# A change to a kernel

A Trainium2 kernel in raw Bass. Each change is traced through the code before it is run; then its result is given, and at the end why.

## The inputs

From the reference program:

~~~python
kernel_name = 'mk_adaln_d2_jaxref_r8_ba14d4'
~~~

The reference program's inputs, by name, type and shape:

~~~text
L0_attn_x: float32 [32, 256, 128]
L0_attn_Wq: float32 [128, 128]
L0_attn_Wk: float32 [128, 128]
L0_attn_Wv: float32 [128, 128]
L0_attn_Wo: float32 [128, 128]
L0_attn_ln_g: float32 [128]
L0_attn_ln_b: float32 [128]
L0_attn_head_scales: float32 [8]
L0_attn_head_dirs: float32 [8, 3]
L0_ffn_gate_w: bfloat16 [32, 128]
L0_ffn_bias: float32 [32]
L0_ffn_W1: bfloat16 [32, 128, 64]
L0_ffn_W3: bfloat16 [32, 128, 64]
L0_ffn_W2: bfloat16 [32, 64, 128]
L0_ffn_sw1: bfloat16 [64, 128]
L0_ffn_sw3: bfloat16 [64, 128]
L0_ffn_sw2: bfloat16 [128, 64]
L0_c: float32 [32, 128]
L0_wmod: float32 [128, 768]
L1_attn_Wk: float32 [128, 128]
L1_attn_bk: float32 [128]
L1_attn_Wq: float32 [128, 128]
L1_attn_bq: float32 [128]
L1_attn_Wv: float32 [128, 128]
L1_attn_bv: float32 [128]
L1_attn_Wbeta: float32 [16, 128]
L1_attn_bbeta: float32 [16]
L1_attn_conv_k: float32 [128, 4]
L1_attn_conv_q: float32 [128, 4]
L1_attn_conv_v: float32 [128, 4]
L1_attn_rms_w: float32 [8]
L1_attn_Wout: float32 [128, 128]
L1_attn_bout: float32 [128]
L1_ffn_norm_scale: float32 [128]
L1_ffn_w_router: float32 [8, 128]
L1_ffn_w_up: float32 [8, 704, 128]
L1_ffn_w_down: float32 [8, 128, 352]
L1_c: float32 [32, 128]
L1_wmod: float32 [128, 768]
~~~

## The kernel

This version passes the check below. Parts that the changes do not touch are left out, as marked.

~~~python
from contextlib import ExitStack
import numpy as np
import concourse.bass as bass
from concourse import mybir
F32 = mybir.dt.float32
BF16 = mybir.dt.bfloat16
U32 = mybir.dt.uint32
ALU = mybir.AluOpType
ACT = mybir.ActivationFunctionType
AX = mybir.AxisListType
B, T, D = 32, 256, 128
N = B * T
# ... lines 13 to 18 left out
GROUPS, PER = 2, 4
SLOT = 32
KB = T // SLOT
# ... lines 22 to 25 left out
H1, DH1, CONV = 16, 8, 4
# ... lines 27 to 30 left out
def constants():
    p = np.arange(128)
    quad, slot = p // SLOT, p % SLOT
# ... lines 34 to 45 left out
    f["own_in_pair"] = (quad % 2)[:, None] == np.arange(2)[None, :]
# ... lines 47 to 55 left out
    h = p // DH1
# ... lines 57 to 62 left out
    f["less_own"] = -1.0 * (p[:, None] % DH1 == np.arange(DH1)[None, :])
    t = np.arange(1, T + 1, dtype=np.float64)
    f["step"] = np.broadcast_to(t, (128, T))
    f["of_key"] = (quad % 2 == 0)[:, None]
    f["of_query"] = (quad % 2 == 1)[:, None]
# ... lines 68 to 85 left out
def table_columns(tables):
    at, out = 0, {}
    for k, v in tables.items():
        out[k] = (at, at + v.shape[1])
        at += v.shape[1]
    return out, at
# ... lines 92 to 96 left out
class Scope(ExitStack):
# ... lines 98 to 101 left out
    def sb(self, name, shape, dt=F32):
        return self.enter_context(self.nc.sbuf_tensor(f"{self.name}_{name}", shape, dt))
    def ps(self, name, shape=(128, 512), dt=F32):
        return self.enter_context(self.nc.psum_tensor(f"{self.name}_{name}", list(shape), dt))
    def sems(self, names, tag=""):
        made = {n: self.nc.alloc_semaphore(f"{self.name}_{n}{tag}") for n in names.split()}
        self.taken += made.values()
        return Named(made)
# ... lines 110 to 122 left out
def refine_roots(nc, dve, y, t, v, made, at):
    if at:
        dve.wait_ge(made, at)
    nc.vector.scalar_tensor_tensor(t, y, Rstd.CUBE, y, ALU.mult, ALU.mult).then_inc(made, 1)
    dve.wait_ge(made, at + 1)
    nc.vector.tensor_tensor(t, t, v, ALU.mult).then_inc(made, 1)
    dve.wait_ge(made, at + 2)
    nc.vector.scalar_tensor_tensor(t, t, -1.25 / Rstd.CUBE, t, ALU.add, ALU.mult).then_inc(made, 1)
    dve.wait_ge(made, at + 3)
    nc.vector.scalar_tensor_tensor(y, t, 1.875, y, ALU.add, ALU.mult).then_inc(made, 1)
    dve.wait_ge(made, at + 4)
    nc.vector.scalar_tensor_tensor(t, y, -0.5, y, ALU.mult, ALU.mult).then_inc(made, 1)
    dve.wait_ge(made, at + 5)
    nc.vector.tensor_tensor(t, t, v, ALU.mult).then_inc(made, 1)
    dve.wait_ge(made, at + 6)
# ... lines 138 to 142 left out
def load_phase(nc, dram, g):
# ... lines 144 to 146 left out
    with Scope(nc, "load") as s:
# ... lines 148 to 169 left out
        c = s.sems("ln_in stats moments v guess newton shift c_in wmod0_in wmod1_in tables_in tables_bf_in silu_done"
                   " mod_done mod_read abs_done sign_done sign_scaled mod_ready")
        k = [s.sems("rows_in0 rows_in1 rows_in2 rows_in3 unit by_channel modulated by_token unit2 by_channel2 xn x_turned passed", par) for par in range(PAR)]
# ... lines 173 to 175 left out
        both = range(PAR)
# ... lines 177 to 200 left out
        def _(pe):
# ... lines 202 to 223 left out
            def tokens(i):
                for par in both:
# ... lines 226 to 231 left out
                    last.then_inc(k[par].by_token, 1)
# ... lines 233 to 258 left out
        def _(act):
            def modulate(i):
                for par in both:
                    act.wait_ge(k[par].by_channel, i + 1)
                    if i > 2:
                        act.wait_ge(k[par].by_token, i - 2)
# ... lines 265 to 271 left out
            def norm2(i):
                run = i + 1
                act.wait_ge(c.shift, run + 1)
                for par in both:
                    act.wait_ge(k[par].by_token, i + 1)
# ... lines 277 to 300 left out
        def _(dve):
# ... lines 302 to 307 left out
            def token_stats(i):
                for par in both:
                    dve.wait_ge(k[par].by_token, i + 1)
# ... lines 311 to 402 left out
WIDE = tuple(T - SLOT * n for n in range(KB))
GEO_A, GEO_B, GEO_C = ((0, 0), (1, 256), (7, 480)), ((2, 0), (3, 192), (4, 352)), ((5, 256), (6, 352))
GEO_AT = {**{n: c for n, c in GEO_A}, **{n: 512 + c for n, c in GEO_B}, **{n: 992 + c - 256 for n, c in GEO_C}}
A, B_, C = 3, 4, 5
NU = 5
PAIRS, HALF = PER // 2, 2 * SLOT
PAIR_OFF = [SLOT * (2 * (n // 2) * (n // 2 + 1) + n % 2 * (2 * (n // 2) + 2)) for n in range(KB + 1)]
def attention_phase(nc, dram, g):
    with Scope(nc, "attn") as s:
# ... lines 412 to 421 left out
        v_rows = s.sb("v_rows", [128, KB, GROUPS, DH0])
# ... lines 423 to 433 left out
        scaled = s.sb("scaled", [128, PAIRS * 2, KB, DH0])
# ... lines 435 to 438 left out
        q_rows_ps, k_wide_ps = (s.ps(name) for name in ("q_rows", "k_wide"))
        O = s.ps("out", (128, PAIRS, 2 * T))
        k = s.sems("w_in cleared signed ones share_ready qk_made v_made rows_made crossed sines straight qk_ready q_diag v_turned"
                   " v_diag keys_copied key_diag ran_max moving"
                   " att_turned att_weighed geo_weighed recip coef scaled combined out_turned mixed_turned out_made gated"
                   " x_done")
        by_unit = [s.sems("made max_read exped", n) for n in range(NU + 1)]
# ... lines 446 to 449 left out
        both = range(GROUPS)
# ... lines 451 to 466 left out
        def _(pe):
# ... lines 468 to 548 left out
            def mix(b):
                pe.wait_ge(k.v_turned, min(b + 2, B))
                pe.wait_ge(k.mixed_turned, b + 1)
                nc.tensor.matmul(k_wide_ps[:, T:2 * T], wo[:, :], ao[:, :], start=True, stop=True).then_inc(k.out_made, 1)
# ... lines 553 to 560 left out
            for b in range(B):
# ... lines 562 to 565 left out
                geo(b, par, A, GEO_A)
# ... lines 567 to 581 left out
        def _(act):
            act.wait_ge(k.cleared, 3)
            def geo_exps(b, u, parts):
# ... lines 585 to 588 left out
                at, size = GEO_AT[parts[0][0]], sum(WIDE[n] for n, _ in parts)
                nc.scalar.activation(p_geo[:, :, at:at + size], S[:, :, c:c + size], ACT.Exp).then_inc(by_unit[u].exped, 1)
# ... lines 591 to 605 left out
            def gate(b):
                act.wait_ge(k.out_made, b + 1)
                act.wait_ge(k.x_done, b)
                nc.scalar.activation(gated[:, :], k_wide_ps[:, T:2 * T], ACT.Copy, scale=g.mod[:, 0, 2, bass.ds(b, 1)])\
# ... lines 610 to 613 left out
            for b in range(B):
                att_exps(b, 2)
                geo_exps(b, C, GEO_C)
                geo_exps(b, A, GEO_A)
# ... lines 618 to 627 left out
        def _(dve):
            def front_qk(b):
# ... lines 630 to 632 left out
                cos = g.t("rope")[:, 0:T][:, None, :].to_broadcast([128, 2, T])
                nc.vector.tensor_tensor(straight[:, :, :], two(q_rows_ps[:, :]), cos, ALU.mult).then_inc(k.straight, 1)
            def front_v(b):
                dve.wait_ge(k.v_made, b + 1)
                dve.wait_ge(k.v_diag, GROUPS * b)
                nc.vector.transpose(v_rows[:, :, :, :].rearrange("p n g d -> p (n g d)"), k_wide_ps[:, 0:T]).then_inc(k.v_turned, 1)
# ... lines 639 to 672 left out
            def turn_mixed(b):
                dve.wait_ge(k.combined, b + 1)
                dve.wait_ge(k.out_made, b)
# ... lines 676 to 720 left out
        def _(pool):
            def diagonal(out, rows, mask, heads, size):
                return nc.gpsimd.tensor_tensor(out, rows[:, :, None, :].to_broadcast([128, KB, heads, size]),
                                               mask[:, None, :, None].to_broadcast([128, KB, heads, size]), ALU.mult)
            def combine(b):
                pool.wait_ge(k.recip, b + 1)
                nc.gpsimd.tensor_tensor(coef[:, :, :], coef[:, :, :],
                                        share[:, :, :].rearrange("p o s -> p (o s)")[:, :, None].to_broadcast([128, 2 * PAIRS, KB]),
# ... lines 729 to 731 left out
                nc.gpsimd.tensor_tensor(scaled[:, :, :, :].rearrange("p o n d -> p (o n) d"),
                                        oT[:, :, :, 0:DH0].rearrange("p o n d -> p (o n) d"),
                                        coef[:, :, :].rearrange("p o n -> p (o n)")[:, :, None].to_broadcast([128, 2 * PAIRS * KB, DH0]),
                                        ALU.mult).then_inc(k.scaled, 1)
                pool.wait_ge(k.scaled, b + 1)
                if b > 0:
                    pool.wait_ge(k.mixed_turned, b)
                kinds = scaled[:, :, :, :].rearrange("p (o s) n d -> p o s n d", s=2)
                nc.gpsimd.tensor_tensor(aoT[:, :, :, :].rearrange("p n o d -> p o n d"), kinds[:, :, 0], kinds[:, :, 1], ALU.add)\
                    .then_inc(k.combined, 1)
            def rotate(b, par):
                pool.wait_ge(k.crossed, b + 1)
                sin = g.t("rope")[:, T:2 * T][:, None, :].to_broadcast([128, 2, T])
# ... lines 745 to 753 left out
            def spread_values(b):
                pool.wait_ge(k.v_turned, b + 1)
                pool.wait_ge(k.geo_weighed, b)
                for gr in both:
                    diagonal(v_diag[:, gr, :, :, 0:DH0], v_rows[:, :, gr, :], g.t("own_in_pair"), 2, DH0).then_inc(k.v_diag, 1)
# ... lines 759 to 800 left out
    def __call__(self, ins, wait=True):
# ... lines 802 to 808 left out
TILES = CH // 128
ROW = D + E0
def route_phase(nc, dram, g):
# ... lines 812 to 817 left out
    with Scope(nc, "route") as s:
# ... lines 819 to 822 left out
        before = s.sb("before", [128, 128], BF16)
# ... lines 824 to 845 left out
        place = s.sb("place", [128, SIDE, E0])
# ... lines 847 to 857 left out
        c = s.sems("w_in experts_in zeroed consts cleared zero_out centered squared var var_turned v guess newton inv unit modulated"
                   " logits turned score rows_read route mask placed counted owned slot spread off by_slot slots_added"
                   " slots_done held tail by_slot_rest")
        rows_out = [s.sems("rows_out", n).rows_out for n in range(2)]
# ... lines 862 to 871 left out
        def _(sp):
            sp.dma_start(gate_w[:, :], dram["gate_w"]).then_inc(c.w_in, 16)
            sp.dma_start(bias[:, :], dram["gate_bias"].to_broadcast([128, E0])).then_inc(c.w_in, 16)
            for held, name in ((g.sw_bf[:, :, :], "sw13"), (g.sw2_bf[:, :], "sw2"), (g.w13_bf[:, :, :], "w13"), (g.w2_bf[:, :, :], "w2")):
                sp.dma_start(held, dram[name]).then_inc(c.experts_in, 16)
            sp.wait_ge(c.zeroed, 1)
# ... lines 878 to 962 left out
        def _(act):
# ... lines 964 to 980 left out
            def copy_rows(i):
# ... lines 982 to 984 left out
                nc.scalar.activation(rows[:, i % 2, :, 0:D], var[:, :].rearrange("p (j c) -> p j c", c=D), ACT.Copy).then_inc(c.rows_read, 1)
            def weigh(i):
                at = i % 2
# ... lines 988 to 990 left out
                nc.scalar.activation(by_expert[:, at, 1], by_expert[:, at, 0], ACT.Copy, scale=g.t("row_no")[:, 0:1])
                for j in range(SIDE):
                    last = nc.scalar.activation(by_expert[:, at, 2, j * K0:(j + 1) * K0], by_expert[:, at, 0, j * K0:(j + 1) * K0],
                                                ACT.Copy, scale=float(i * SIDE + j))
# ... lines 995 to 1030 left out
        def _(dve):
            nc.vector.memset(zero[:, :], 0.0).then_inc(c.zeroed, 1)
# ... lines 1033 to 1035 left out
            nc.vector.tensor_copy(before[:, :], g.t("before")).then_inc(c.consts, 1)
# ... lines 1037 to 1041 left out
            def norm(i):
# ... lines 1043 to 1056 left out
                nc.vector.transpose(inv[:, :].rearrange("p (n i) -> p n i", i=SLOT),
                                    root_y[:, :, None].to_broadcast([128, PAR * RC, SLOT])).then_inc(c.inv, 1)
# ... lines 1059 to 1062 left out
            def choose(i):
                then = Chain(dve, c.route, STEPS, i)
                dve.wait_ge(c.score, i + 1)
                then(nc.vector.tensor_tensor(biased[:, :, :], score[:, i % 2], bias[:, None, :].to_broadcast([128, SIDE, E0]), ALU.add))
# ... lines 1067 to 1078 left out
                then(nc.vector.tensor_tensor(by_expert[:, i % 2, 0],
                                             g.t("iota")[:, None, 0:E0].to_broadcast([128, CHOICES, E0]),
                                             chosen[:, :, :].rearrange("p j c -> p (j c)")[:, :, None].to_broadcast([128, CHOICES, E0]),
# ... lines 1082 to 1094 left out
                then(nc.vector.tensor_tensor(rows[:, i % 2, :, D:ROW], gates[:, :, :], total[:, :, None].to_broadcast([128, SIDE, E0]), ALU.mult))
                then(nc.vector.tensor_copy(seen[:, :], total[:, 0:1]))
            def rank(i):
                dve.wait_ge(c.mask, i + 1)
                nc.vector.tensor_tensor(place[:, :, :], counts[:, 0:SIDE * E0].rearrange("p (j e) -> p j e", e=E0),
                                        base[:, None, :].to_broadcast([128, SIDE, E0]), ALU.add).then_inc(c.placed, 1)
                dve.wait_ge(c.placed, i + 1)
                nc.vector.tensor_tensor(base[:, :], base[:, :], counts[:, SIDE * E0:WIDTH], ALU.add).then_inc(c.counted, 1)
                nc.vector.tensor_tensor(own[:, :, :, :], onehots(i), place[:, :, None, :].to_broadcast([128, SIDE, K0, E0]),
# ... lines 1104 to 1134 left out
def experts_phase(nc, dram, g):
    LAST = E0 // PAR - 1
    AHEAD = 8
    with Scope(nc, "exp") as s:
# ... lines 1139 to 1153 left out
        c = s.sems("sw_ready w13 w2 turned x_copied up gate hid down y up_s gate_s hid_s shared x_done added0 added1")
        gathered = [s.sems("gathered", n).gathered for n in range(LAST + 1)]
# ... lines 1156 to 1177 left out
        def _(pe):
# ... lines 1179 to 1185 left out
            def make_up(i):
# ... lines 1187 to 1189 left out
                for half in range(2):
                    for par in range(PAR):
                        at = (half * PAR + par) * 128
                        last = nc.tensor.matmul(up[i % 2][0:I0, at:at + 128], w13[:, i * PAR + par, half * I0:(half + 1) * I0],
# ... lines 1194 to 1227 left out
        def _(act):
            def copy_x(i):
                act.wait_ge(c.turned, i + 1)
                act.wait_ge(c.up, i)
                nc.scalar.activation(xgT[:, :, :].rearrange("p n t -> p (n t)"), turned[:, 0:PAR * 128], ACT.Copy).then_inc(c.x_copied, 1)
# ... lines 1233 to 1241 left out
            nc.scalar.activation(sw2[:, :], g.sw2_bf[:, :], ACT.Copy).then_inc(c.sw_ready, 1)
            nc.scalar.activation(w2[:, :, :], g.w2_bf[:, :, :], ACT.Copy).then_inc(c.w2, 1)
# ... lines 1244 to 1287 left out
GT = 8
def project_phase(nc, dram, g):
# ... lines 1290 to 1294 left out
    with Scope(nc, "proj") as s:
        w = s.sb("w", [128, 3, 128])
        wb = s.sb("wb", [128, H1])
        wb_wide = s.sb("wb_wide", [128, H1, DH1])
# ... lines 1299 to 1322 left out
        c = s.sems("w_in wide zeroed picks stats moments norm_v own guess newton shift length inv_made scale_made"
                   " tap_sum v_ready")
        k = [s.sems("rows_even rows_odd summed turned x_added x_even x_odd by_token unit by_channel modulated made0 made1 made2 made3"
# ... lines 1326 to 1330 left out
        both = range(PAR)
        halves = range(BPC)
        kept = (g.xT, g.qT, g.xnT)
# ... lines 1334 to 1337 left out
        def row_parts(i, par):
            return [x[:, cols(i, par)].rearrange("p (r c) -> p r c", c=D) for x in (g.bT, g.qT)]
# ... lines 1340 to 1349 left out
        def _(sp):
# ... lines 1351 to 1360 left out
            sp.dma_start(v_taps[:, :, :].rearrange("p k c -> p (k c)"), dram["v_taps"].to_broadcast([128, CONV * 128]))\
# ... lines 1362 to 1376 left out
        def _(pe):
# ... lines 1378 to 1385 left out
            def back(i):
                for par in both:
# ... lines 1388 to 1391 left out
                    last.then_inc(k[par].by_token, 1)
# ... lines 1393 to 1479 left out
        def _(act):
            def norm(i):
                act.wait_ge(c.shift, i + 1)
                for par in both:
                    act.wait_ge(k[par].by_token, i + 1)
# ... lines 1485 to 1536 left out
            def step(i):
                if i == 0:
                    act.wait_ge(c.zeroed, 2)
# ... lines 1540 to 1556 left out
        def _(dve):
            nc.vector.memset(pad[:, :, :, :, :, 0:LEAD].rearrange("p a b n j t -> p (a b n j) t"), 0.0).then_inc(c.zeroed, 1)
            nc.vector.memset(h3[:, :, :, :, 0:LEAD].rearrange("p a b j t -> p (a b j) t"), 0.0).then_inc(c.zeroed, 1)
            def prepare():
                dve.wait_ge(c.w_in, 80)
                nc.vector.tensor_copy(wb_wide[:, :, :], wb[:, :, None].to_broadcast([128, H1, DH1])).then_inc(c.wide, 1)
                nc.vector.tensor_tensor(last_bias[:, :], bias[:, 0:3], taps[:, :, LEAD], ALU.mult).then_inc(c.wide, 1)
                nc.vector.tensor_tensor(w_v[:, :, :], w[:, 2, :][:, None, :].to_broadcast([128, CONV, 128]), v_taps[:, :, :], ALU.mult)\
# ... lines 1565 to 1584 left out
            def statistics(i):
                for par in both:
                    dve.wait_ge(k[par].by_token, i + 1)
# ... lines 1588 to 1666 left out
        def _(pool):
            def sum_rows(i):
                for par in both:
                    pool.wait_ge((k[par].rows_even, k[par].rows_odd)[i % 2], 32 * (i // 2 + 1))
                    one, other = row_parts(i, par)
                    nc.gpsimd.tensor_tensor(one, one, other, ALU.add).then_inc(k[par].summed, 1)
            def fix(i):
                for par in both:
                    pool.wait_ge(k[par].kept_v, i + 1)
                    if i == 0:
                        pool.wait_ge(c.v_ready, 2)
                    v = g.vT[:, cols(i, par)].rearrange("p (b t) -> p b t", t=T)[:, :, 0:LEAD]
                    nc.gpsimd.tensor_tensor(v, v, v_fix[:, None, :].to_broadcast([128, BPC, LEAD]), ALU.add).then_inc(k[par].fixed, 1)
            def rates_of_keys(i):
                for par in both:
                    pool.wait_ge(k[par].k_done, i + 1)
                    pool.wait_ge(k[par].v_done, i + 1)
                    rate = g.bT[:, cols(i, par)]
                    nc.gpsimd.tensor_tensor(rate, g.kT[:, cols(i, par)], rate, ALU.mult)\
                        .then_inc(k[par].b_done, 1)
            def values(i):
                for par in both:
                    pool.wait_ge(k[par].silu, i + 1)
                    pool.wait_ge(k[par].rate, i + 1)
                    v = g.vT[:, cols(i, par)]
                    nc.gpsimd.tensor_tensor(v, v, g.bT[:, cols(i, par)], ALU.mult).then_inc(k[par].v_done, 1)
            def weights():
                nc.gpsimd.tensor_scalar(inv_scale[:, :], g.t("step"), 1.0, 0.5, ALU.add, ALU.mult).then_inc(c.scale_made, 1)
                pool.wait_ge(c.scale_made, 1)
                nc.gpsimd.tensor_tensor(inv_scale[:, :], inv_scale[:, :], g.t("step"), ALU.mult).then_inc(c.scale_made, 1)
                pool.wait_ge(c.scale_made, 2)
                nc.gpsimd.tensor_scalar(inv_scale[:, :], inv_scale[:, :], g.t("of_query"), g.t("of_key"), ALU.mult, ALU.add)\
                    .then_inc(c.scale_made, 1)
            def quiet(i):
                if there(i):
                    for par in both:
                        pool.wait_ge(k[par].conv1, LEAD * (i + 1))
                else:
                    pool.wait_ge(c.inv_made, i)
            def step(i):
                if i == -2:
                    sum_rows(0)
                    weights()
                    for half in halves:
                        nc.gpsimd.tensor_scalar(pick[:, half, :].rearrange("p (h d) -> p h d", d=DH1),
                                                g.t("by_head")[:, :, None].to_broadcast([128, HEADS, DH1]),
                                                g.t("of_half")[:, half:half + 1], None, ALU.mult).then_inc(c.picks, 1)
                if i >= 0:
                    quiet(i)
                if there(i - 1):
                    values(i - 1)
                if there(i):
                    fix(i)
                if there(i - 1):
                    rates_of_keys(i - 1)
                if 1 <= i + 3 <= LAST:
                    sum_rows(i + 3)
            rounds(step)
def delta_phase(nc, dram, g):
    COLS = B * DH1
    HALF = B // 2
    PAIRS = T // 2
    BODY = 2 * GT
    BODIES = T // BODY
    QUAD = 4
    QUADS = T // QUAD
    CHUNKS = 8
    RING = 8
    AHEAD = 3
    LATER = 5
    PRE = PAIRS // CHUNKS
    with Scope(nc, "delta") as s:
        W = s.sb("W", [128, RING, DH1, B])
        sW = s.sb("sW", [128, RING, COLS])
        A = s.sb("A", [128, 8, COLS])
        m1 = s.sb("m1", [128, 2, 2, DH1, HALF])
        m3 = s.sb("m3", [128, 2, QUAD, DH1, B])
        v_own = s.sb("v_own", [128, AHEAD, DH1, GT, B])
        v_rows = s.sb("v_rows", [128, 2, GT, B])
        prod = s.sb("prod", [128, 2, B, PRE])
        k_rows, q_rows = (prod[:, n].rearrange("p b n -> p (b n)").rearrange("p (g t b) -> p g t b", g=2, b=B) for n in range(2))
# ... lines 1748 to 1760 stand in the diff
            flat = m3[:, chunk % 2].rearrange("p t d b -> p (t d b)")[:, n * B * PRE:(n + 1) * B * PRE]
            return flat.rearrange("p (b n) -> p b n", b=B)
        def some(h):
            return slice(h * HALF, (h + 1) * HALF)
        def corrections(h, n):
            return u[h][n][:, 0:COLS]
        def changes(h, n):
            return u[h][n][:, COLS:2 * COLS].rearrange("p (t d b) -> p t d b", t=2, d=DH1)
        def overlap(chunk):
            return u[chunk % 2][chunk // 2 % 2][:, :]
        def bodies(eng, body):
            body(0)
            for i in range(1, BODIES - 1):
                body(i)
            body(BODIES - 1)
        def late(i, n):
            return not isinstance(i, int) or n > 0
        @block.tensor
        def _(pe):
            for chunk in range(CHUNKS):
                pe.wait_ge(k.product, chunk + 1)
                if chunk >= 4:
                    pe.wait_ge(k.cut, 2 * (chunk - 3))
                nc.tensor.matmul(overlap(chunk), g.t("same_head"), prod[:, chunk % 2].rearrange("p b n -> p (b n)"),
                                 start=True, stop=True).then_inc(k.overlap, 1)
            pe.wait_ge(k.pairs_ready, CHUNKS)
            def values(i, pp, h):
                group = 2 * i + pp // 4
                if pp % 4 == 0 and h == 0:
                    pe.wait_ge(k.v_in, group + 1)
                moving = v_own[:, group % AHEAD, :, 2 * (pp % 4):2 * (pp % 4) + 2, some(h)].rearrange("p d t b -> p t d b")
                nc.tensor.matmul(corrections(h, pp % 2), g.t("same_head"), moving, start=True, stop=False)
            def correct(i, pp, h):
                pe.wait_ge(by_half[h].m1, 8 * i + pp + 1)
                nc.tensor.matmul(corrections(h, pp % 2), g.t("same_head"), m1[:, h].rearrange("p t d b -> p (t d b)"),
                                 start=False, stop=True).then_inc(by_half[h].u, 1)
            def outputs(quad, parity):
                pe.wait_ge(k.m3, quad + 1)
                pe.wait_ge(k.m3_last, quad + 1)
                if late(quad, quad - 1):
                    pe.wait_ge(k.evac, quad - 1)
                for half in range(2):
                    for j in range(4):
                        last = nc.tensor.matmul(out_ps[parity][SLOT * j:SLOT * j + SLOT, 0:QUAD * B], g.t(f"head_sum{half}"),
# ... lines 1805 to 1825 stand in the diff
        @block.scalar
        def _(act):
            def rates(i, group):
                if late(i, 2 * i + group - 1):
                    for h in range(2):
                        act.wait_ge(by_half[h].m1, 4 * (2 * i + group - 1))
                first = BODY * i + GT * group
                nc.scalar.activation(b_ps[group % 2][:, 0:GT * B].rearrange("p (t b) -> p t b", b=B),
                                     by_token(g.bT, first, GT), ACT.Copy).then_inc(k.b_in, 1)
            def rows_of_values(group):
                if group > 1:
                    act.wait_ge(k.v_in, group - 1)
                nc.scalar.activation(v_rows[:, group % 2], by_token(g.vT, GT * group, GT), ACT.Copy).then_inc(k.v_rows, 1)
            def rows_of_keys(group):
                if group > 1:
                    for h in range(2):
                        act.wait_ge(by_half[h].m2, 4 * (group - 1))
                nc.scalar.activation(k_rows[:, group % 2], by_token(g.kT, GT * group, GT), ACT.Copy).then_inc(k.k_rows, 1)
# ... lines 1844 to 1851 stand in the diff
                    if group >= AHEAD:
                        for h in range(2):
                            act.wait_ge(by_half[h].u, 4 * (group - AHEAD + 1))
                ins = nc.scalar.activation(v_own[:, group % AHEAD, d], v_rows[:, group % 2], ACT.Copy,
                                           scale=g.t("less_own")[:, d:d + 1])
                if d == DH1 - 1:
                    ins.then_inc(k.v_in, 1)
            def scale(step):
                act.wait_ge(by_half[1].W, step + 1)
                if step % 4 == 0 and step >= RING:
                    act.wait_ge(k.A, step - 4)
                nc.scalar.activation(sW[:, step % RING, :], W[:, step % RING].rearrange("p d b -> p (d b)"), ACT.Copy,
                                     scale=g.t("step")[:, bass.ds(step, 1)]).then_inc(k.scaled, 1)
            def evacuate(quad, parity):
                act.wait_ge(k.out_made, quad + 1)
                nc.scalar.activation(by_token(g.vT, QUAD * quad, QUAD),
                                     out_ps[parity][:, 0:QUAD * B].rearrange("p (t b) -> p t b", b=B), ACT.Copy)\
                    .then_inc(k.evac, 1)
            act.wait_ge(k.pairs_ready, 1)
            rates(0, 0)
            rows_of_values(0)
            rows_of_values(1)
            for group in range(AHEAD - 1):
                for d in range(DH1):
                    own_values(group, d)
            rows_of_values(AHEAD - 1)
            act.wait_ge(k.pairs_ready, CHUNKS)
            rows_of_keys(0)
            rows_of_queries(0)
            act.wait_ge(k.zeroed, 3)
            def body(i):
                for pp in range(8):
                    pair = 8 * i + pp
# ... lines 1885 to 1890 stand in the diff
                        for d in range(2 * place, 2 * place + 2):
                            own_values(group + AHEAD - 1, d)
                    if place == 3 and group + AHEAD < T // GT:
                        rows_of_values(group + AHEAD)
                    if pair > 0:
                        scale(2 * pair - 2)
                        scale(2 * pair - 1)
                    if place == 3 and group + 1 < T // GT:
                        rows_of_queries(group + 1)
                    if pp % 2 == 1 and pair >= LATER + 2:
                        evacuate((pair - LATER - 2) // 2, (pair - LATER - 2) // 2 % 2)
            bodies(act, body)
            scale(T - 2)
            scale(T - 1)
            for quad in range(QUADS - 3, QUADS):
                evacuate(quad, quad % 2)
        @block.vector
        def _(dve):
            nc.vector.memset(W[:, RING - 1], 0.0).then_inc(k.zeroed, 1)
            nc.vector.memset(A[:, 7], 0.0).then_inc(k.zeroed, 1)
            nc.vector.memset(prod[:, 0, 0, 0:1], 0.0).then_inc(k.zeroed, 1)
            for chunk in range(CHUNKS):
                dve.wait_ge(k.overlap, chunk + 1)
                c = overlap(chunk).rearrange("p (b n) -> p b n", b=B)
                for n, x in enumerate((g.bT, g.vT)):
                    nc.vector.tensor_tensor(part(chunk, n), c, of_pairs(x, chunk, 0), ALU.mult).then_inc(k.cut, 1)
                for n, x in enumerate((g.bT, g.vT)):
                    dve.wait_ge(k.cut, 2 * chunk + n + 1)
                    ins = nc.vector.tensor_tensor(of_pairs(x, chunk, 1), of_pairs(x, chunk, 1), part(chunk, n),
                                                  ALU.subtract)
                ins.then_inc(k.pairs_ready, 1)
            dve.wait_ge(k.zeroed, 3)
            def product(i, pp, h):
                pair = 8 * i + pp
                if pp % 4 == 0 and h == 0:
                    dve.wait_ge(k.b_in, 2 * i + pp // 4 + 1)
                if late(i, pair):
                    dve.wait_ge(by_half[h].W, 2 * pair)
                state = W[:, (2 * pp - 1) % RING, :, some(h)][:, None, :, :].to_broadcast([128, 2, DH1, HALF])
                rate = b_ps[pp // 4][:, 2 * (pp % 4) * B:(2 * (pp % 4) + 2) * B].rearrange("p (t b) -> p t b", b=B)
                nc.vector.tensor_tensor(m1[:, h], state, rate[:, :, None, some(h)].to_broadcast([128, 2, DH1, HALF]),
                                        ALU.mult).then_inc(by_half[h].m1, 1)
            def change(i, pp, h):
                pair = 8 * i + pp
                dve.wait_ge(by_half[h].u, pair + 1)
                if pp % 4 == 0 and h == 0:
                    dve.wait_ge(k.k_rows, pair // 4 + 1)
                key = k_rows[:, pair // 4 % 2, 2 * (pp % 4):2 * (pp % 4) + 2, some(h)][:, :, None, :].to_broadcast([128, 2, DH1, HALF])
                nc.vector.tensor_tensor(changes(h, pp % 2), corrections(h, pp % 2).rearrange("p (t d b) -> p t d b", t=2, d=DH1),
                                        key, ALU.mult).then_inc(by_half[h].m2, 1)
            def update(i, pp, h, n):
                pair = 8 * i + pp
                step = 2 * pair + n
                if n == 0:
                    dve.wait_ge(by_half[h].m2, pair + 1)
                if late(i, step):
                    dve.wait_ge(by_half[h].W, step)
                if step % 4 == 0 and h == 0 and step >= RING:
                    dve.wait_ge(k.scaled, step - 4)
                t = 2 * pp + n
                nc.vector.tensor_tensor(W[:, t % RING, :, some(h)], W[:, (t - 1) % RING, :, some(h)],
                                        changes(h, pp % 2)[:, n], ALU.subtract).then_inc(by_half[h].W, 1)
            def last_of_quad(quad):
                dve.wait_ge(k.A, QUAD * (quad + 1))
# ... lines 1955 to 1963 stand in the diff
            def body(i):
                for pp in range(8):
                    pair = 8 * i + pp
                    before = (i, pp - 1) if pp else (i - 1, 7)
                    following = (i, pp + 1) if pp < 7 else (i + 1, 0)
                    change(i, pp, 0)
                    if late(i, pair):
                        update(*before, 1, 1)
                    update(i, pp, 0, 0)
                    product(i, pp, 1)
                    update(i, pp, 0, 1)
                    if not (isinstance(i, int) and pair == PAIRS - 1):
                        product(*following, 0)
                    if pair >= 4 and pair % 2 == 0:
                        last_of_quad((pair - 4) // 2)
                    change(i, pp, 1)
                    update(i, pp, 1, 0)
            bodies(dve, body)
            update(BODIES - 1, 7, 1, 1)
            for quad in range(QUADS - 2, QUADS):
                last_of_quad(quad)
        @block.gpsimd
        def _(pool):
            for chunk in range(CHUNKS):
                if chunk == 0:
                    pool.wait_ge(k.zeroed, 3)
                if chunk >= 2:
                    pool.wait_ge(k.overlap, chunk - 1)
                nc.gpsimd.tensor_tensor(prod[:, chunk % 2], of_pairs(g.bT, chunk, 1), of_pairs(g.kT, chunk, 0), ALU.mult)\
                    .then_inc(k.product, 1)
            def body(i):
                for t in range(BODY):
                    step = BODY * i + t
                    pool.wait_ge(k.scaled, step + 1)
                    if late(i, step):
                        pool.wait_ge(k.A, step)
                    if late(i, (step - t % 4) // 4 if isinstance(i, int) else 1) and t % 4 == 0:
                        pool.wait_ge(k.m3, 4 * i + t // 4)
                    if t % QUAD == QUAD - 1 and 4 * i + t // QUAD > 1:
                        pool.wait_ge(k.m3_last, 4 * i + t // QUAD - 1)
                    nc.gpsimd.tensor_tensor(A[:, t % 8], A[:, (t - 1) % 8], sW[:, t % RING], ALU.add).then_inc(k.A, 1)
                    if t % QUAD == QUAD - 1:
                        quad = 4 * i + t // QUAD
                        pool.wait_ge(k.A, step)
                        if late(i, quad - 1):
                            pool.wait_ge(k.out_made, quad - 1)
                        if quad % 2 == 0:
                            pool.wait_ge(k.q_rows, quad // 2 + 1)
                        first = t // QUAD % 2 * QUAD
                        sums = A[:, first:first + QUAD - 1].rearrange("p t (d b) -> p t d b", d=DH1)
                        query = q_rows[:, quad // 2 % 2, first:first + QUAD - 1][:, :, None, :].to_broadcast([128, QUAD - 1, DH1, B])
                        nc.gpsimd.tensor_tensor(m3[:, t // QUAD % 2, 0:QUAD - 1], sums, query, ALU.mult).then_inc(k.m3, 1)
            bodies(pool, body)
def mix_phase(nc, dram, g):
    I32 = mybir.dt.int32
    HEADS = H1
    SIDE = PAR * TILES
    ROOT = Rstd.STEPS
    RMS, NORM, HEAD = slice(0, SIDE), slice(SIDE, 2 * SIDE), slice(2 * SIDE, 2 * SIDE + SIDE * HEADS)
    ROUTE = 17
    MASKED = 14
    FAR = -3.0e38
    LAST = NCH // PAR - 1
    PIECES = 4
    FLIGHT = 3
    with Scope(nc, "mix") as s:
        w_out = s.sb("w_out", [128, D])
        router = s.sb("router", [128, E1])
        per_channel = s.sb("per_channel", [128, 3])
        sq = s.sb("sq", [128, 2, PAR, CH])
        stats = s.sb("stats", [128, SIDE, 6])
        moments = s.sb("moments", [128, SIDE, 2])
        root_v = s.sb("root_v", [128, HEAD.stop])
        root_y = s.sb("root_y", [128, 2, HEAD.stop])
        root_t = s.sb("root_t", [128, HEAD.stop])
        shift = s.sb("shift", [128, 2, SIDE])
        inv_t = s.sb("inv_t", [128, 128])
        pick = s.sb("pick", [128, SIDE, 128])
        on = s.sb("on", [128, PAR, CH])
        mixed = s.sb("mixed", [128, PAR, CH])
# ... lines 2044 to 2058 left out
        before = s.sb("before", [128, 128], BF16)
# ... lines 2060 to 2068 left out
        less = s.sb("less", [128, SIDE, E1 + K1])
        ex = s.sb("ex", [128, SIDE, E1 + K1])
        total = s.sb("total", [128, SIDE])
        place = s.sb("place", [128, SIDE, E1])
# ... lines 2073 to 2082 left out
        c = s.sems("w_in w_ready x_first x_rest up_in up_scaled down_in consts picks region filled spare_in fills_in table ids_made"
                   " heads heads_read row_sums sums_read norm_v guess newton shift stats moments narrow narrow_out"
                   " logits scored route mask placed counted owned ranked exp named slots")
        k = [s.sems("sq0 wide on out_made mixed x_added by_token unit by_channel modulated sq2 turned rows_read skipped",
                    par) for par in range(PAR)]
        sent = list(s.sems("sent0 sent1 sent2").values())
        block = s.block(drain=False)
        cols = lambda i, par: bass.ds(i * (PAR * CH) + par * CH, CH)
        both = range(PAR)
# ... lines 2092 to 2112 left out
        def _(pe):
# ... lines 2114 to 2141 left out
            def project_out(i, par):
                pe.wait_ge(k[par].on, i + 1)
                nc.tensor.matmul(mid[par][:, :], w_out[:, :], on[:, par, :], start=True, stop=True).then_inc(k[par].out_made, 1)
            def back(i):
                for par in both:
# ... lines 2147 to 2152 left out
                    last.then_inc(k[par].by_token, 1)
# ... lines 2154 to 2224 left out
        def _(act):
# ... lines 2226 to 2230 left out
            def narrow(i):
# ... lines 2232 to 2235 left out
                nc.scalar.activation(inv_t[:, :], narrow_ps, ACT.Copy).then_inc(c.narrow_out, 1)
            def norm(i):
                act.wait_ge(c.shift, i + 1)
                for par in both:
                    act.wait_ge(k[par].by_token, i + 1)
# ... lines 2241 to 2248 left out
            def add_bias(i, par):
                act.wait_ge(k[par].out_made, i + 1)
# ... lines 2251 to 2271 left out
            def copy_rows(i, par):
# ... lines 2273 to 2278 left out
                for r in range(TILES):
                    j = par * TILES + r
                    last = nc.scalar.activation(rows[:, i % 2, par, r, :, 0:D],
                                                rowt[par][:, None, 128 * r:128 * r + 128].to_broadcast([128, K1, D]),
                                                ACT.Copy, scale=root_y[:, (i + 1) % 2, j:j + 1])
                last.then_inc(k[par].rows_read, 1)
            def exps(i):
                act.wait_ge(c.route, ROUTE * i + MASKED)
                nc.scalar.activation(ex[:, :, :], less[:, :, :], ACT.Exp).then_inc(c.exp, 1)
            def scale_up(n):
# ... lines 2289 to 2291 left out
                nc.scalar.activation(some, some, ACT.Copy, scale=per_channel[:, 2:3]).then_inc(c.up_scaled, 1)
# ... lines 2293 to 2323 left out
        def _(dve):
            nc.vector.tensor_copy(before[:, :], g.t("before")).then_inc(c.consts, 1)
# ... lines 2326 to 2330 left out
            def roots(run, heads, norm, rms):
# ... lines 2332 to 2344 left out
                if heads is not None:
                    dve.wait_ge(c.heads, heads + 1)
                    nc.vector.tensor_scalar(root_v[:, HEAD], head_sums, 1.0 / DH1, RMS_EPS, ALU.mult, ALU.add)\
# ... lines 2348 to 2365 left out
            def scale_heads(i):
                for par in both:
                    dve.wait_ge(k[par].wide, i + 1)
                    if i > 0:
                        dve.wait_ge(k[par].out_made, i)
# ... lines 2371 to 2381 left out
            def statistics(i):
                for par in both:
                    dve.wait_ge(k[par].by_token, i + 1)
# ... lines 2385 to 2391 left out
            def skip(i):
                for par in both:
                    dve.wait_ge(k[par].modulated, i + 1)
                    dve.wait_ge(k[par].by_token, i + 1)
# ... lines 2396 to 2401 left out
            def choose(i):
# ... lines 2403 to 2405 left out
                nc.vector.tensor_tensor(score[:, :, :], logits.rearrange("p (j e) -> p j e", e=E1),
                                        root_y[:, (i + 1) % 2, RMS][:, :, None].to_broadcast([128, SIDE, E1]), ALU.mult).then_inc(c.scored, 1)
                dve.wait_ge(c.scored, i + 1)
                def first_best(scores, n):
                    then(nc.vector.tensor_reduce(best[:, :, n], scores[:, :, :], AX.X, ALU.max))
                    then(nc.vector.tensor_tensor(tied[:, :, :], scores[:, :, :], best[:, :, n:n + 1].to_broadcast([128, SIDE, E1]),
                                                 ALU.is_equal))
                    then(nc.vector.tensor_tensor(tied[:, :, :], tied[:, :, :], from_end[:, None, :].to_broadcast([128, SIDE, E1]),
                                                 ALU.mult))
                    if n == 0:
                        if i > 0:
                            dve.wait_ge(c.exp, i)
                        then(nc.vector.tensor_tensor(less[:, :, 0:E1], scores[:, :, :], best[:, :, 0:1].to_broadcast([128, SIDE, E1]),
                                                     ALU.subtract), wait=False)
                    then(nc.vector.tensor_reduce(first[:, :], tied[:, :, :], AX.X, ALU.max))
                    then(nc.vector.tensor_tensor(onehot[:, :, n, :], tied[:, :, :], first[:, :, None].to_broadcast([128, SIDE, E1]),
# ... lines 2422 to 2425 left out
                then(nc.vector.tensor_tensor(less[:, :, E1:E1 + K1], best[:, :, :], best[:, :, 0:1].to_broadcast([128, SIDE, K1]),
# ... lines 2427 to 2432 left out
            def rank(i):
# ... lines 2434 to 2436 left out
                nc.vector.tensor_tensor(place[:, :, :], counts[:, 0:SIDE * E1].rearrange("p (j e) -> p j e", e=E1),
                                        base[:, None, :].to_broadcast([128, SIDE, E1]), ALU.add).then_inc(c.placed, 1)
                dve.wait_ge(c.placed, i + 1)
                nc.vector.tensor_tensor(base[:, :], base[:, :], counts[:, SIDE * E1:(SIDE + 1) * E1], ALU.add).then_inc(c.counted, 1)
                nc.vector.tensor_tensor(own[:, :, :, :], onehot[:, :, :, :], place[:, :, None, :].to_broadcast([128, SIDE, K1, E1]),
# ... lines 2442 to 2446 left out
            def share(i, then):
# ... lines 2448 to 2453 left out
                then(nc.vector.tensor_tensor(shares, ex[:, :, E1:E1 + K1], total[:, :, None].to_broadcast([128, SIDE, K1]), ALU.mult))
            def tile_table():
# ... lines 2456 to 2464 left out
                table(nc.vector.tensor_tensor(past[:, :, :], g.t("iota")[:, :, None].to_broadcast([128, TILES1, E1]),
                                              ends[:, None, :].to_broadcast([128, TILES1, E1]), ALU.is_ge))
                table(nc.vector.tensor_reduce(of_tile[:, :], past[:, :, :], AX.X, ALU.add))
                table(nc.vector.tensor_scalar(g.tile_expert[:, :], of_tile[:, :], E1 - 1.0, None, ALU.min), wait=False)
                table(nc.vector.tensor_tensor(past[:, :, :], past[:, :, :], jump[:, None, :].to_broadcast([128, TILES1, E1]), ALU.mult))
# ... lines 2470 to 2504 left out
        def _(pool):
# ... lines 2506 to 2518 left out
            def send(i):
# ... lines 2520 to 2531 left out
                for par in both:
                    pool.wait_ge(k[par].rows_read, i + 1)
                    for j in range(TILES):
                        for n in range(K1):
                            at = (first + par * TILES + j) * K1 + n
                            if at >= FLIGHT:
                                pool.wait_ge(sent[at % FLIGHT], 16 * (at // FLIGHT))
                            nc.gpsimd.indirect_dma_start(g.rows1, bass.IndirectOffsetOnAxis(slot[:, at:at + 1], 0),
                                                         rows[:, i % 2, par, j, n, :], None).then_inc(sent[at % FLIGHT], 16)
# ... lines 2541 to 2545 left out
def ffn_phase(nc, dram, g):
# ... lines 2547 to 2550 left out
    WIDE = P * 128
    with Scope(nc, "ffn") as s:
# ... lines 2553 to 2559 left out
        ring = [s.sems("loaded sent", n) for n in range(RING)]
        padded = s.sems("padded").padded
        k = [s.sems("w_val w_gate turned x_copied gate val sg hid down y", par) for par in range(2)]
# ... lines 2563 to 2620 left out
        def _(act):
            def copy_x(n):
# ... lines 2623 to 2626 left out
                nc.scalar.activation(xgT[:, n % 4, :], x_ps[par][:, 0:128], ACT.Copy).then_inc(k[par].x_copied, 1)
            def bring_gate(n):
# ... lines 2629 to 2631 left out
                nc.scalar.activation(w_up[:, n % 4, 1, 0:HID], g.w_up[:, bass.ds(e * 2 + 1, 1), :].rearrange("c o h -> c (o h)"),
                                     ACT.Copy).then_inc(k[n % 2].w_gate, 1)
# ... lines 2634 to 2680 left out
def combine_phase(nc, dram, g, out):
    DEEP = 4
    with Scope(nc, "comb") as s:
# ... lines 2684 to 2689 left out
        k = s.sems("mixed turned y back copied")
        rows_in = list(s.sems("in0 in1 in2 in3").values())
        sent = list(s.sems("out0 out1 out2 out3").values())
# ... lines 2693 to 2726 left out
        def _(act):
            for c in range(NCH):
# ... lines 2729 to 2731 left out
                nc.scalar.activation(done[:, c % DEEP].rearrange("p r c -> p (r c)"), by_row[c % 2][:, :], ACT.Copy).then_inc(k.copied, 1)
# ... lines 2733 to 2760 left out
def launch_arrays(inputs):
# ... lines 2762 to 2764 left out
    out["tables"] = np.concatenate(list(f.values()), 1)
    out["tables_bf"] = np.concatenate(list(bf.values()), 1)
# ... lines 2767 to 2778 left out
    for gr in range(GROUPS):
        for h in range(PER):
            head = gr * PER + h
            to = a["L0_attn_head_dirs"][head]
            for at in (h, PER + 2 * h, PER + 2 * h + 1):
                dirs[head, :GEO_D, :, gr, at] = to[:, None]
# ... lines 2785 to 2794 left out
    out["b1"] = np.stack([a[f"L1_attn_b{n}"] for n in "kqv"] + [np.repeat(a["L1_attn_bbeta"], DH1)], 1)
    out["taps"] = np.stack([a[f"L1_attn_conv_{n}"] for n in "kqv"], 1)
    out["v_taps"] = a["L1_attn_conv_v"].T.reshape(1, -1)
    at = np.arange(D)
    channel = DH1 * (at % H1) + 4 * (at // H1 % 2) + at // SLOT
# ... lines 2800 to 2807 left out
def build(nc, dram, out):
# ... lines 2809 to 2811 left out
    with ExitStack() as ctx:
# ... lines 2813 to 2838 left out
        g.qT = rates.enter_context(nc.sbuf_tensor("qT", [128, N], F32))
# ... lines 2840 to 2866 left out
~~~

## The check

Each version is built for the chip and then run in the instruction-level simulator with its race detector on. The run must end, and the outputs must be finite and agree with the reference within bounds. A version can fail by a data race, a semaphore race, a deadlock, NaN or inf, wrong values, a read of memory that it has not written, or a refusal by the build. The simulator fills memory that was never written with NaN and refuses most reads of bytes that still belong to an earlier tile.

## Change 1, to the kernel above

~~~diff
--- before.py
+++ after.py
@@ -1748,13 +1748,18 @@
         u = [[s.ps(f"u{h}{n}") for n in range(2)] for h in range(2)]
         b_ps = [s.ps(f"b{n}") for n in range(2)]
         out_ps = [s.ps(f"out{n}") for n in range(2)]
-        k = s.sems("zeroed product overlap cut less pairs_ready b_in v_rows v_in k_rows q_rows scaled A m3 m3_last out_made evac")
+        k = s.sems("zeroed product overlap cut less pairs_ready b_in v_rows v_in k_rows q_rows q_last scaled A m3 m3_last out_made evac")
         by_half = [s.sems("m1 u m2 W", h) for h in range(2)]
         block = s.block()
         def by_batch(x, first, count):
             return x[:, :].rearrange("p (b t) -> p b t", t=T)[:, :, bass.ds(first, count)]
         def by_token(x, first, count):
             return by_batch(x, first, count).rearrange("p b t -> p t b")
+        def by_quad(x, group):
+            quads = x[:, :].rearrange("p (b n t) -> p n t b", n=QUADS, t=QUAD)
+            return quads[:, 2 * group:2 * group + 2]
+        def last_queries(group):
+            return b_ps[(group + 1) % 2][:, GT * B:GT * B + 2 * B].rearrange("p (n b) -> p n b", b=B)
         def of_pairs(x, chunk, odd):
             return x[:, :].rearrange("p (b n two) -> p two b n", n=PAIRS, two=2)[:, odd, :, chunk * PRE:(chunk + 1) * PRE]
         def part(chunk, n):
@@ -1805,21 +1810,19 @@
                                                 m3[:, parity, :, 4 * half + j, :], start=half == 0, stop=half == 1,
                                                 tile_position=(0, SLOT * j))
                 last.then_inc(k.out_made, 1)
-            for h in range(2):
-                values(0, 0, h)
+            values(0, 0, 0)
             def body(i):
                 for pp in range(8):
                     pair = 8 * i + pp
                     final = isinstance(i, int) and 8 * i + pp == PAIRS - 1
                     following = (i, pp + 1) if pp < 7 else (i + 1, 0)
                     correct(i, pp, 0)
+                    values(i, pp, 1)
                     if not final:
                         values(*following, 0)
                     if pair >= LATER and (pair - LATER) % 2 == 1:
                         outputs((pair - LATER) // 2, (pair - LATER) // 2 % 2)
                     correct(i, pp, 1)
-                    if not final:
-                        values(*following, 1)
             bodies(pe, body)
             for quad in range((PAIRS - LATER) // 2, QUADS):
                 outputs(quad, quad % 2)
@@ -1844,8 +1847,15 @@
             def rows_of_queries(group):
                 if group > 1:
                     act.wait_ge(k.m3, 2 * (group - 1))
+                nc.scalar.activation(q_rows[:, group % 2].rearrange("p (n t) b -> p n t b", t=QUAD)[:, :, 0:QUAD - 1],
+                                     by_quad(g.qT, group)[:, :, 0:QUAD - 1], ACT.Copy).then_inc(k.q_rows, 1)
+            def queries_of_last(group):
+                for h in range(2):
+                    if group > 0:
+                        act.wait_ge(by_half[h].m1, 4 * group)
+                if group > 1:
                     act.wait_ge(k.m3_last, 2 * (group - 1))
-                nc.scalar.activation(q_rows[:, group % 2], by_token(g.qT, GT * group, GT), ACT.Copy).then_inc(k.q_rows, 1)
+                nc.scalar.activation(last_queries(group), by_quad(g.qT, group)[:, :, QUAD - 1], ACT.Copy).then_inc(k.q_last, 1)
             def own_values(group, d):
                 if d == 0:
                     act.wait_ge(k.v_rows, group + 1)
@@ -1885,6 +1895,8 @@
                     group, place = 2 * i + pp // 4, pp % 4
                     if place == 0 and group + 1 < T // GT:
                         rates((group + 1) // 2, (group + 1) % 2)
+                    if place == 0:
+                        queries_of_last(group)
                     if place == 1 and group + 1 < T // GT:
                         rows_of_keys(group + 1)
                     if group + AHEAD - 1 < T // GT:
@@ -1955,9 +1967,9 @@
                 if quad > 1:
                     dve.wait_ge(k.out_made, quad - 1)
                 if quad % 2 == 0:
-                    dve.wait_ge(k.q_rows, quad // 2 + 1)
+                    dve.wait_ge(k.q_last, quad // 2 + 1)
                 at = quad % 2 * QUAD + QUAD - 1
-                query = q_rows[:, quad // 2 % 2, at][:, None, :].to_broadcast([128, DH1, B])
+                query = last_queries(quad // 2)[:, quad % 2][:, None, :].to_broadcast([128, DH1, B])
                 nc.vector.tensor_tensor(m3[:, quad % 2, QUAD - 1], A[:, at].rearrange("p (d b) -> p d b", d=DH1), query, ALU.mult)\
                     .then_inc(k.m3_last, 1)
             product(0, 0, 0)
~~~

### Trace

1. The hunks, in order.
- H1: adds the semaphore `q_last`.
- H2: adds `by_quad(x, group)`, shape [128, 2, 4, 32], and `last_queries(group)`, columns 256:320 of PSUM bank `b_ps[(group+1)%2]`, shape [128, 2, 32].
- H3: the PE prologue keeps only `values(0,0,0)`. `values(i,pp,1)` moves to just after `correct(i,pp,0)` of its own pair. It touches banks `u[1][pp%2]` and `v_own`.
- H4: `rows_of_queries` copies only t = 0..2 of each quad and loses its `m3_last` wait. The new `queries_of_last` writes `last_queries(group)` after waits on `m1` and `m3_last`, and increments `q_last`.
- H5: ACT calls `queries_of_last(group)` at `place == 0`, after `rates`.
- H6: `last_of_quad` waits on `q_last` and reads `last_queries(quad//2)` from PSUM.

2. Shapes and legality. N = 32·64·4 = 8192, so `by_quad` splits token 4n+t correctly, and group g covers quads 2g and 2g+1. Rates use columns 0:256 of the 512 in a bank, and the last queries use 256:320 with no overlap. The ACT write is fp32 into PSUM. `last_of_quad` reads `A` from SBUF and one input from PSUM. The Trainium skill, PSUM — Partial Sum Buffer, allows a VectorE instruction at most one PSUM tensor input, which this meets. One semaphore is added.

3. `q_rows`. Rows 3 and 7 of each slot are no longer written under that name. Pool reads `first:first + QUAD - 1`, which is rows 0..2 or 4..6, all written. DVE was the reader of rows 3 and 7 and now reads PSUM, so the dropped `m3_last` wait has nothing left to guard. The rewrite of slot g%2 waits `m3 >= 2(g-1)`, meaning quads up to 2g-3 are done, and 2g-3 is the last quad of group g-2.

4. Moved `values(P,1)`, P = 8i+pp. Its `start=True` matmul writes `u[1][P%2]`, which DVE last used in `change(P-2,1)` and `update(P-2,1,n)`. It now follows `correct(P,0)`, which waits `by_half[0].m1 >= P+1`, the completion of `product(P,0)`. DVE issues that in iteration P-1, after `update(P-2,1,1)` and `update(P-1,0,1)`. `product(P,0)` waits only on half 0's `W`, but the skill's PSUM page states the VectorE queue is strict FIFO. The old position stood behind `correct(P-2,1)`-level progress one step later than `product(P-1,1)`; precisely, it followed `correct(P-1,1)`, waiting on `product(P-1,1)`, which precedes `product(P,0)` on DVE. `correct(P-1,1)` still precedes the new position in PE order, so every former wait remains in front of it. For P = 0, `values(0,0,0)` carries `v_in >= 1` and `pairs_ready >= 8` comes earlier. The group still opens before `correct(P,1)` closes it, and matmuls in between go to other banks. `v_own` is rewritten only after `u >= 4(group-2)` on both halves, which follows `values(P,1)`. Nothing is lost in this hunk.

5. Who else uses bank `b_ps[(g+1)%2]`? `product(P,h)` reads `b_ps[pp//4]`, which is bank (P//4)%2. So the bank is read by the products of groups g-1 and g+1, and by `last_of_quad` of quads 2g and 2g+1. The skill's PSUM page states that ScalarE and VectorE in one bank and quadrant collide even on disjoint columns, so each pairing needs an order.

6. `queries_of_last(g)` against the products of group g-1. It waits `m1 >= 4g` on both halves, covering pairs 0..4g-1. For g=1 that is `m1 >= 4`, and for g=31 it is `m1 >= 124`. This pairing is ordered.

7. `last_of_quad(q)` position: DVE iteration 2q+4. Quads 2g and 2g+1 are read in iterations 4g+4 and 4g+6, while the products of group g+1 read the same bank on the same engine. It waits `q_last >= g+1`, the g+1-th increment. The next ACT write to that bank is `rates(g+3)`, which waits `m1 >= 4(g+2)` on both halves. For g=0 that is `product(7,1)` in iteration 7, which comes after `last_of_quad(1)` in iteration 6 on the FIFO queue. `queries_of_last(g+2)` waits `m3_last >= 2(g+1)`, directly covering quad 2g+1. The tail quads 62 and 63 wait `q_last >= 32`, given at pair 124, with no later write. These pairings are ordered.

8. `queries_of_last(g)` against the products of group g+1. ACT issues `rates(g+1)` with `.then_inc(k.b_in, 1)` first, then `queries_of_last(g)` into the same bank. `product(4g+4, 0)` waits only `b_in >= g+2`, which is raised by `rates(g+1)`, the instruction before the new write. Does anything else order the new write ahead of that read?
- For g=0: `product(4,0)` is issued in DVE iteration 3 after `update(3,0,1)`. The first `q_last` wait is `last_of_quad(0)` in iteration 4, which is too late.
- Indirect waits on ACT: `change` waits `k_rows` at pp%4==0. For pair 0 this is `k_rows >= 1` from the prologue, and `k_rows >= 2` is first awaited in iteration 4.
- `update` waits `scaled >= step-4` for step%4==0 and step >= 8. The first such step is 8, pair 4, in iteration 4, after `product(4,0)`.
- `last_of_quad` does not run before iteration 4, so no wait on `k.A` appears earlier.

9. The path through PE, g=0. `values(4,0)` waits `v_in >= 2`, and the prologue made groups 0 and 1 before the body. DVE's waits on `u` for pairs up to 3 therefore carry only `v_in >= 1`. `outputs` begins at pair 6. No ACT increment later than `b_in = 2` reaches DVE before `product(4,0)`. The write to `b_ps[1][:, 256:320]` and the read of `b_ps[1][:, 0:64]` are on different engines, in one bank on all 128 partitions, with no chain in either direction.

10. A middle trip, g=2. `product(12,0)` is in iteration 11, after `update(10,0,0)` with step 20, which waits `scaled >= 16`. `scale(15)` is issued at ACT pair 8, after `queries_of_last(2)` in that same pair. So later groups are ordered through `scaled`. For g=1, step 12 waits `scaled >= 8`, from `scale(7)` at ACT pair 4, also after the write. Only g=0 lacks it: its counterpart, step 4, is excluded by `step >= RING`.

11. Deadlock. `queries_of_last(g)` needs `product(4g-1,1)` and `last_of_quad(2g-3)` in iteration 4g-2, which needs `k.A` up to step 8g-9. Those scales were issued at ACT pair 4g-4 or earlier. No cycle forms.

12. Weighing. In time, the short ACT copy probably finishes long before `product(4,0)`, so values should be right. The missing order in steps 8 and 9 holds on every schedule, though: ACT's write of `last_queries(0)` and DVE's read in `product(0,4,0)` share bank `b_ps[1]` with only `b_in` from the preceding instruction between them. The bytes are disjoint, so the report depends on bank-level tracking of PSUM. The forecast is a PSUM bank conflict reported as a data race.

Verdict before the run: it fails with a data race (chance of passing: 27 in 100).

### Result

The version failed with a data race.

~~~text
PsumBankConflict: PSUM bank conflict (core 0): DVE READ(delta_b1) and the earlier Activation WRITE(delta_b1) both use PSUM bank 5, partitions 0-31, and nothing orders them: the earlier instruction is Activation instruction #1411 and engine DVE is only synchronized with Activation instructions through #1410.
Prior Instruction I-18222 : ACT Activation out=[dt.float32@delta_b1_set+256:[[512, 128], [1, 64]]] in=[dt.float32@qT_set+3:[[8192, 128], [4, 2], [256, 32]], 0, 1, 0] func=ActivationFunctionType.Copy  update:S[delta_q_last]++1
Current Instruction I-19803 : DVE TensorTensor wait:S[delta_W0]>=8 out=[dt.float32@delta_m1_set:[[512, 128], [1, 256]]] in=[dt.float32@delta_W_set+1792:[[2048, 128], [0, 2], [32, 8], [1, 16]], dt.float32@delta_b1_set:[[512, 128], [32, 2], [0, 8], [1, 16]]] op=AluOpType.mult  update:S[delta_m10]++1
~~~

## Trying a fix

Step 8 found it, with step 9: #1411 is `queries_of_last(0)`, writing columns 256:320 of `delta_b1`; #1410, through which DVE is synchronized, is `rates(0, 1)`, and I-19803 is `product(0, 4, 0)`. Issuing the query copy before `rates` lets the existing `b_in` wait cover both writes.

~~~diff
--- before.py
+++ after.py
@@ -1894,8 +1894,8 @@
                     pair = 8 * i + pp
                     group, place = 2 * i + pp // 4, pp % 4
+                    if place == 0:
+                        queries_of_last(group)
                     if place == 0 and group + 1 < T // GT:
                         rates((group + 1) // 2, (group + 1) % 2)
-                    if place == 0:
-                        queries_of_last(group)
                     if place == 1 and group + 1 < T // GT:
                         rows_of_keys(group + 1)
~~~

`product(4g+4, 0)` waits `b_in >= g+2`, now raised after the query copy in the same queue. The `rates` call now also stands behind `m3_last >= 2(g-1)`, given by DVE in iteration 4g-2, before it needs those rates in 4g+3, so no cycle appears. Both writes still wait `m1 >= 4g`. A second fault hidden in the moved `values` or the partial `q_rows` copy remains possible, but recounting finds none, so a pass is likely. Chance of passing: 90 in 100.

The patched version passed the check.

The run confirms that with `queries_of_last(group)` first, the existing `b_in` wait orders both ScalarE writes; the patched version was not run on a chip. The patch cures the fault and keeps the change. It gives up only the place of `rates`, now behind the query copy; the `m3_last` wait adds little, since `m1 >= 4g` already follows that product on DVE. The moved `values` and partial `q_rows` copy were not tested alone.

## Why change 1 failed

The rule, from the Trainium skill, PSUM — Partial Sum Buffer, is that two engines must be kept apart per bank and quadrant, not per address. In the original kernel `rates` was the bank's only ACT writer in this phase, so `b_in` sufficed.

On a chip an overlap would raise `PSUM_COLLISION` and mostly give the reader wrong data; whether the two overlap in time is not run.

The trace in hindsight. Step 8 decided it: it named the exact pair and showed that `b_in >= g+2` comes from the instruction before the new write; step 10 rightly confined the gap to g=0.

Step 9 has one false detail: "waits on `u` for pairs up to 3 therefore carry only `v_in >= 1`". `correct` of pair 3, half 1, follows `values` of pair 4, so it carries `v_in >= 2`. It is harmless: that increment comes from the prologue, and `change` awaits it after the product. "Waits only" in steps 4 and 8 is too strong: the first product of a group after the first waits both `by_half[h].W` and `b_in`, but `W` is raised by DVE itself and carries no ACT order here. In step 7 only quad 62 waits `q_last >= 32`; quad 63 follows it on DVE.

The result settles step 12's doubt: the checker tracks banks. "Probably finishes long before" was a guess, not run. Steps 4 and 7 lean on DVE queue order. Step 4 need not: `correct(P-1,1)` waits for `product(P-1,1)`, which waits `by_half[1].W >= 2(P-1)`, raised by `update(P-2,1,1)`. Step 7's use of it for `rates(g+3)` is not tested by the patched version, where `queries_of_last(g+2)`, with its wait `m3_last >= 2(g+1)`, comes first.

To carry over. When a new write goes into spare columns of a PSUM bank that another engine also uses, check that each access of that engine to the same bank and quadrant is ordered with the write: a later one by a wait, direct or through other waits, on an increment raised by the write, by a later compute instruction of the writing engine or by a drain of it (a trailing nop's is no completion signal), and an earlier one by a wait that stands before the write. Run the first trip by hand, since the indirect waits that cover later trips can be absent or empty there: at time step 4 of `update` the guard `step >= RING` drops the wait, and without the guard it would be `scaled >= 0`, which orders nothing.
